# Placement of the gate-bias matmul in the routing stage of a block-FFT convolution plus top-1 MoE kernel with hand-written semaphores

A Trainium2 kernel in raw Bass, reviewed for correctness before it was run.

## The reference

~~~python
import numpy as np
import jax
import jax.numpy as jnp
def _softmax(x, axis=-1):
    return jax.nn.softmax(x, axis=axis)
def _gelu(x):
    return jax.nn.gelu(x, approximate=True)
def _silu(x):
    return jax.nn.silu(x)
def _sigmoid(x):
    return jax.nn.sigmoid(x)
def _layernorm(x, axis=-1, eps=1e-05):
    m = jnp.mean(x, axis=axis, keepdims=True)
    v = jnp.var(x, axis=axis, keepdims=True)
    return (x - m) / jnp.sqrt(v + eps)
def _scatter_add(tgt, idx, src, axis=0):
    return tgt.at[idx].add(src)
def _segment_sum(src, seg, n):
    return jax.ops.segment_sum(src, seg, n)
kernel_name = 'mk_seq_preln_d1_jaxref_r8_d2c7a4'
def setup_inputs(seed: int=0):
    np.random.seed(seed)
    _w = jnp.asarray
    def _L0_attn_setup():
        import jax, jax.numpy as jnp
        import numpy as np
        key = jax.random.key(seed)
        kx, kt = jax.random.split(key)
        b, n, d = (4, 512, 128)
        x = jax.random.normal(kx, (b, n, d), dtype=jnp.float32)
        t = jax.random.normal(kt, (n, d), dtype=jnp.float32)
        return {'x': x, 't': t}
    _L0_attn_in = _L0_attn_setup()
    def _L0_ffn_setup():
        import jax, jax.numpy as jnp
        import numpy as np
        D = 128
        N_EXP = 8
        TOP_K = 1
        key = jax.random.key(seed)
        ks = jax.random.split(key, 7)
        s = 0.02
        return {'x': jax.random.normal(ks[0], (4, 256, D), jnp.float32), 'gate_w': jax.random.normal(ks[1], (D, N_EXP), jnp.float32) * s, 'gate_b': jnp.zeros((N_EXP,), jnp.float32), 'w1': jax.random.normal(ks[2], (N_EXP, D, 4 * D), jnp.float32) * s, 'b1': jnp.zeros((N_EXP, 4 * D), jnp.float32), 'w2': jax.random.normal(ks[3], (N_EXP, 4 * D, D), jnp.float32) * s, 'b2': jnp.zeros((N_EXP, D), jnp.float32)}
    _L0_ffn_in = _L0_ffn_setup()
    _d = {'L0_attn_x': _L0_attn_in['x'], 'L0_attn_t': _L0_attn_in['t'], 'L0_ffn_gate_w': _L0_ffn_in['gate_w'], 'L0_ffn_gate_b': _L0_ffn_in['gate_b'], 'L0_ffn_w1': _L0_ffn_in['w1'], 'L0_ffn_b1': _L0_ffn_in['b1'], 'L0_ffn_w2': _L0_ffn_in['w2'], 'L0_ffn_b2': _L0_ffn_in['b2']}
    _x0 = _d['L0_attn_x']
    _d['L0_attn_x'] = jax.random.normal(jax.random.fold_in(jax.random.key(seed), 1), (4, 512, 128), dtype=_x0.dtype)
    del _x0
    return _d
def reference(L0_attn_x, L0_attn_t, L0_ffn_gate_w, L0_ffn_gate_b, L0_ffn_w1, L0_ffn_b1, L0_ffn_w2, L0_ffn_b2):
    def _L0_attn_ref(x, t):
        import jax, jax.numpy as jnp
        import numpy as np
        b, n, d = x.shape
        L = 2 * n
        xf = jnp.fft.rfft(x.astype(jnp.float32), n=L, axis=1)
        tf = jnp.fft.rfft(t.astype(jnp.float32), n=L, axis=0)
        y = jnp.fft.irfft(xf * tf[None], n=L, axis=1)[:, :n, :]
        return y.astype(x.dtype)
    def _L0_ffn_ref(x, gate_w, gate_b, w1, b1, w2, b2):
        import jax, jax.numpy as jnp
        import numpy as np
        D = 128
        N_EXP = 8
        TOP_K = 1
        b, s, d = x.shape
        xf = x.reshape(-1, d)
        logits = xf @ gate_w + gate_b
        pb = jax.nn.softmax(logits, axis=-1)
        _, idx = jax.lax.top_k(pb, TOP_K)
        sel = jnp.any(idx[:, :, None] == jnp.arange(N_EXP)[None, None, :], axis=1)
        weights = pb * sel
        def expert_step(acc, params):
            w1e, b1e, w2e, b2e, wgt = params
            h = jax.nn.gelu(xf @ w1e + b1e, approximate=False)
            y = h @ w2e + b2e
            return (acc + wgt[:, None] * y, None)
        out0 = jnp.zeros_like(xf)
        out, _ = jax.lax.scan(expert_step, out0, (w1, b1, w2, b2, weights.T))
        return out.reshape(b, s, d)
    x = L0_attn_x
    x = x + _L0_attn_ref(_layernorm(x, axis=-1), L0_attn_t)
    x = x + _L0_ffn_ref(_layernorm(x, axis=-1), L0_ffn_gate_w, L0_ffn_gate_b, L0_ffn_w1, L0_ffn_b1, L0_ffn_w2, L0_ffn_b2)
    return x
_drawn_inputs = setup_inputs
def setup_inputs(seed=0):
    import zlib
    import numpy as np
    out = dict(_drawn_inputs(seed))
    spreads = {'L0_ffn_gate_b': (0.0, 0.8), 'L0_ffn_b1': (0.0, 0.8), 'L0_ffn_b2': (0.0, 2.0)}
    factors = {'L0_ffn_gate_w': 8.0, 'L0_ffn_w1': 8.0, 'L0_ffn_w2': 8.0}
    for name, (base, spread) in spreads.items():
        noise = np.random.default_rng([zlib.crc32(name.encode()), seed]).standard_normal(out[name].shape)
        drawn = base * np.exp(spread * noise) if base else spread * noise
        out[name] = jnp.asarray(drawn.astype(out[name].dtype))
    for name, factor in factors.items():
        out[name] = (out[name] * factor).astype(out[name].dtype)
    return out
~~~

## The kernel before

This version failed with a data race:

~~~text
PsumBankConflict: PSUM bank conflict (core 0): PE WRITE(ps) and the earlier DVE READ(ps) both use PSUM bank 0, partitions 0-31, and nothing orders them: the earlier instruction is DVE instruction #83 and engine PE is only synchronized with DVE instructions through #81. Two engines may not access one 2048-byte PSUM bank within the same 32-partition quadrant at the same time, reads included and whether or not their bytes overlap (here partitions 0-127 on DVE and 0-127 on PE): the bank is one single-ported RAM per partition and the hardware does not arbitrate. On trn2 the NEFF runs to completion and NRT reports TRAINIUM_NC_ERROR_TYPE_PSUM_COLLISION (NRT_EXEC_COMPLETED_WITH_ERR, code 1004), a colliding read can return corrupted data and a colliding Activation or DVE write is mostly dropped; measured for every pairing of a PE write, an Activation read or write and a DVE read or write in one block, clean across quadrants and across banks. Order the two with a semaphore wait, or put them on different banks. (neuron-cc's scheduler fences such pairs, in a pass concourse does not run; Tile serializes the accesses to each PSUM bank.)
Prior Instruction I-1758 : DVE TensorTensor wait:S[y_conv]>=1 out=[dt.float32@rows_set:[[2112, 128], [132, 4], [1, 128]]] in=[dt.float32@x_sb_set:[[2048, 128], [256, 4], [1, 128]], dt.float32@ps_set:[[4096, 128], [1, 512]]] op=AluOpType.add  update:S[dve_step]++1
[cut]
~~~

~~~python
from contextlib import ExitStack
import concourse.bass as bass
from concourse import mybir
P = 128
ALU = mybir.AluOpType
ACT = mybir.ActivationFunctionType
F32 = mybir.dt.float32
I32 = mybir.dt.int32
U32 = mybir.dt.uint32
AX_X = mybir.AxisListType.X
B, N, D = 4, 512, 128
BLK = 2
S = N // BLK // P
KT = N // 2 // P
G = BLK * B * S
NE = 8
FF = 512
C = FF // P
TILES = G + NE - 1
EPS = 1e-5
ROW = D + 4
RSTD, NMR, WGT, TOK = D, D + 1, D + 2, D + 3
REGION = B * N + P
BLANK = NE * REGION
HG = G // BLK
NOB = 4
M_ID, M_RANK, M_ALT, M_PICK, M_CARRY = 0, P, 2 * P, 2 * P + 2, 2 * P + 2 + NE * HG
M_IOTA = M_CARRY + NE * HG
M_REG = M_IOTA + TILES * NE
M_COLS = M_REG + NE
def build(nc, x, taps, gate_w, gate_b, w1, b1, w2, b2, fwd, inv, misc, tok, out):
    with ExitStack() as ctx:
        def sb(name, shape, dt=F32):
            return ctx.enter_context(nc.sbuf_tensor(name, shape, dt))
        def sem(name):
            return ctx.enter_context(nc.semaphore(name))
        x_sb = sb("x_sb", [P, BLK, B, S, D])
        xn = sb("xn", [P, BLK, S, B, D])
        t_sb = sb("t_sb", [P, BLK, S, D])
        fwd_sb = sb("fwd_sb", [P, S, KT, 2, P])
        inv_sb = sb("inv_sb", [P, KT, 2, S, P])
        misc_sb = sb("misc_sb", [P, M_COLS])
        ones_sb = sb("ones_sb", [P, P])
        tok_sb = sb("tok_sb", [P, G], I32)
        gw_sb = sb("gw_sb", [P, NE])
        gb_sb = sb("gb_sb", [P, NE])
        w1_sb = sb("w1_sb", [P, NE, FF])
        w2_sb = sb("w2_sb", [P, NE, C, D])
        b1_sb = sb("b1_sb", [P, NE, C])
        b2_sb = sb("b2_sb", [P, NE, D])
        st = sb("st", [P, G, 6])
        mv = sb("mv", [P, G, 2])
        var = sb("var", [P, G])
        half = sb("half", [P, G])
        rstd = sb("rstd", [P, G])
        nmr = sb("nmr", [P, G])
        ts = sb("ts", [P, KT, BLK, 2, D])
        k0i = sb("k0i", [P, KT, 2, D])
        k1r = sb("k1r", [P, KT, D])
        k1i = sb("k1i", [P, KT, 2, D])
        pr = sb("pr", [P, KT, 3, 2, 2, N])
        ya = sb("ya", [P, KT, BLK, 2, N])
        rows = sb("rows", [P, G, ROW])
        xT = sb("xT", [P, G, P])
        df, ex, sc, oh, cum, pos = (sb(n, [P, NE, HG]) for n in ("df", "ex", "sc", "oh", "cum", "pos"))
        m8 = sb("m8", [P, 3, HG])
        first = sb("first", [P, BLK + 1, NE])
        cnt = sb("cnt", [P, NE])
        cnti = sb("cnti", [P, 2, NE], I32)
        ends = sb("ends", [P, 3, NE])
        freei = sb("freei", [P, NE], I32)
        slot = sb("slot", [P, G], U32)
        cmp = sb("cmp", [P, 3, TILES, NE])
        ecnt = sb("ecnt", [P, 2, TILES])
        eidx = sb("eidx", [P, TILES], I32)
        tfirst = sb("tfirst", [P, TILES], I32)
        blank = sb("blank", [P, ROW])
        xs = sb("xs", [P, TILES, ROW])
        xsn = sb("xsn", [P, 2, D])
        xsT = sb("xsT", [P, 2, P])
        wst = sb("wst", [P, 2, C, P])
        hT = sb("hT", [P, 2, C, P])
        yb = sb("yb", [P, 2, D])
        ob = sb("ob", [P, NOB, D])
        ib = sb("ib", [P, NOB, 1], U32)
        warm = sb("warm", [P, 2])
        ps = ctx.enter_context(nc.psum_tensor("ps", [P, 8, 512], F32))
        scratch = nc.dram_tensor("scratch", [BLANK + P, ROW], F32)
        x_in = [[sem(f"x_in{k}{h}") for h in range(2)] for k in range(BLK)]
        t_in, fwd_in, inv_in, misc_in, tok_in = (sem(n) for n in ("t_in", "fwd_in", "inv_in", "misc_in", "tok_in"))
        gate_in, w1_in, w2_in, b1_in, b2_in = (sem(n) for n in ("gate_in", "w1_in", "w2_in", "b1_in", "b2_in"))
        dve_step = sem("dve_step")
        pool_step = sem("pool_step")
        ones_set = sem("ones_set")
        half_set = sem("half_set")
        blank_set, blank_out = sem("blank_set"), sem("blank_out")
        free_row, region_set = sem("free_row"), sem("region_set")
        var_done, rstd_done, nmr_done = sem("var_done"), sem("rstd_done"), sem("nmr_done")
        xn_act, xn_dve = sem("xn_act"), sem("xn_dve")
        t_spec, t_copied, k0_done = sem("t_spec"), sem("t_copied"), sem("k0_done")
        x_spec, prods, y_spec, y_conv = sem("x_spec"), sem("prods"), sem("y_spec"), sem("y_conv")
        sums = sem("sums")
        tok_set = sem("tok_set")
        xt_psum, xt_done, logits = sem("xt_psum"), sem("xt_done"), sem("logits")
        df_done, ex_done, oh_done, cum_done, ranked = (sem(n) for n in ("df_done", "ex_done", "oh_done", "cum_done", "ranked"))
        free_done, blanks_out, tfirst_done = sem("free_done"), sem("blanks_out"), sem("tfirst_done")
        eidx_done, slot_done, rows_out = sem("eidx_done"), sem("slot_done"), sem("rows_out")
        xs_in = [sem(f"xs_in{n}") for n in range(TILES)]
        xsn_done, xsT_psum, xsT_done = sem("xsn_done"), sem("xsT_psum"), sem("xsT_done")
        wst_done, h_psum, h_done = sem("wst_done"), sem("h_psum"), sem("h_done")
        y_psum, yb_done, o_done = sem("y_psum"), sem("yb_done"), sem("o_done")
        o_out = [sem(f"o_out{n}") for n in range(NOB)]
        xng = xn.rearrange("p k s b d -> p (k s b) d")
        ident = misc_sb[:, M_ID:M_ID + P]
        rank_w = misc_sb[:, M_RANK:M_RANK + P]
        alt, nalt = misc_sb[:, M_ALT:M_ALT + 1], misc_sb[:, M_ALT + 1:M_ALT + 2]
        pick = misc_sb[:, M_PICK:M_PICK + NE * HG]
        carry = misc_sb[:, M_CARRY:M_CARRY + NE * HG]
        iota = misc_sb[0:1, M_IOTA:M_REG].rearrange("p (t e) -> p t e", e=NE)
        region = misc_sb[:, M_REG:M_COLS]
        lg_ps = ps[:, 0, 0:NE * HG]
        rank_ps = ps[:, 1, 0:NE * HG]
        tot_ps = ps[:, 1, NE * HG:NE * HG + NE]
        def x_group(g):
            k, s, b = g // HG, g // B % S, g % B
            return x_sb[:, k, b, s, :]
        def halves(a, k, h):
            return a.rearrange("p (k s h b) -> p k h s b", k=BLK, s=S, h=2)[:, k, h]
        def flat(a):
            return a.rearrange("p e g -> p (e g)")
        def by_group(a):
            return a.rearrange("p e g -> p g e")
        def all_e(a):
            return a.unsqueeze(1).to_broadcast([P, NE, HG])
        block = ctx.enter_context(nc.Block())
        @block.sync
        def _(sp):
            xv = x.rearrange("b (k p s) d -> k p b (s d)", k=BLK, s=S)
            def load_x(k, h):
                sp.dma_start(x_sb[:, k, 2 * h:2 * h + 2].rearrange("p b s d -> p b (s d)"),
                             xv[k, :, 2 * h:2 * h + 2, :]).then_inc(x_in[k][h], 16)
            load_x(0, 0)
            sp.dma_start(fwd_sb.rearrange("p a b c d -> p (a b c d)"), fwd).then_inc(fwd_in, 16)
            load_x(0, 1)
            load_x(1, 0)
            load_x(1, 1)
            sp.dma_start(inv_sb.rearrange("p a b c d -> p (a b c d)"), inv).then_inc(inv_in, 16)
            sp.dma_start(w1_sb[:], w1.rearrange("e d f -> d e f")).then_inc(w1_in, 16)
            sp.dma_start(w2_sb.rearrange("p e c d -> p e (c d)"),
                         w2.rearrange("e (p c) d -> p e (c d)", c=C)).then_inc(w2_in, 16)
            sp.wait_ge(blank_set, 2)
            sp.dma_start(scratch[BLANK:BLANK + P, :], blank[:]).then_inc(blanks_out, 16)
            sp.wait_ge(free_done, 1)
            for e in range(NE):
                r = sp.value_load(freei[0:1, e:e + 1], min_val=0, max_val=BLANK - P)
                sp.dma_start(scratch[bass.ds(r, P), :], blank[:]).then_inc(blanks_out, 16)
            sp.wait_ge(tfirst_done, 1)
            sp.wait_ge(blanks_out, 16 * (NE + 1))
            sp.wait_ge(rows_out, 16 * G)
            for t in range(TILES):
                r = sp.value_load(tfirst[0:1, t:t + 1], min_val=0, max_val=BLANK)
                sp.dma_start(xs[:, t, :], scratch[bass.ds(r, P), :]).then_inc(xs_in[t], 16)
        @block.scalar
        def _(act):
            act.dma_start(t_sb.rearrange("p k s d -> p k (s d)"),
                          taps.rearrange("(k p s) d -> p k (s d)", k=BLK, s=S)).then_inc(t_in, 16)
            act.dma_start(misc_sb[:], misc).then_inc(misc_in, 16)
            act.dma_start(tok_sb[:], tok).then_inc(tok_in, 16)
            act.dma_start(gw_sb[:], gate_w).then_inc(gate_in, 16)
            act.dma_start(gb_sb[0:1, :], gate_b.partition_broadcast(1)).then_inc(gate_in, 16)
            act.dma_start(b1_sb[:], b1.rearrange("e (p c) -> p e c", c=C)).then_inc(b1_in, 16)
            act.dma_start(b2_sb.rearrange("p e d -> p (e d)"),
                          b2.rearrange("e d -> (e d)").partition_broadcast(P)).then_inc(b2_in, 16)
            def normalize(src, g, scale, bias):
                nc.scalar.activation(xng[:, g, :], src, ACT.Identity, bias=bias, scale=scale).then_inc(xn_act, 1)
            for k in range(BLK):
                for h in range(2):
                    act.wait_ge(nmr_done, 2 * k + h + 1)
                    for g in range(k * HG + 2 * h, k * HG + 2 * h + 2):
                        normalize(x_group(g), g, rstd[:, g:g + 1], nmr[:, g:g + 1])
                    if k == 0 and h == 1:
                        for kt in range(KT):
                            act.wait_ge(t_spec, kt + 1)
                            nc.scalar.activation(ts[:, kt].rearrange("p k r d -> p (k r d)"), ps[:, 6 + kt, :],
                                                 ACT.Copy).then_inc(t_copied, 1)
            def gate_exp(k):
                act.wait_ge(df_done, k + 1)
                nc.scalar.activation(flat(ex), flat(df), ACT.Exp).then_inc(ex_done, 1)
            act.wait_ge(x_spec, 3 * BLK * KT)
            for c in range(BLK * S):
                if c == S:
                    gate_exp(0)
                act.wait_ge(nmr_done, 2 * BLK + c + 1)
                for g in range(B * c, B * c + 2):
                    normalize(rows[:, g, 0:D], g, rows[:, g, RSTD:RSTD + 1], rows[:, g, NMR:NMR + 1])
                act.wait_ge(xt_psum, c + 1)
                nc.scalar.activation(xT[:, B * c:B * c + B, :].rearrange("p g d -> p (g d)"),
                                     ps[:, 4 + c, :], ACT.Copy).then_inc(xt_done, 1)
            gate_exp(1)
            act.wait_ge(half_set, 1)
            nc.scalar.activation(warm[:, 0:1], half[:, 0:1], ACT.Gelu)
            act.wait_ge(b1_in, 16)
            act.wait_ge(eidx_done, 1)
            def step(t, par):
                e = act.value_load(eidx[0:1, t:t + 1], min_val=0, max_val=NE - 1)
                act.wait_ge(h_psum, t + 1)
                if t >= 2:
                    act.wait_ge(y_psum, t - 1)
                for c in range(C):
                    last = nc.scalar.activation(hT[:, par % 2, c, :], ps[:, 2 + par % 2, c * P:(c + 1) * P], ACT.Gelu,
                                                bias=b1_sb[:, bass.ds(e, 1), c])
                last.then_inc(h_done, 1)
            for t in range(TILES):
                step(t, t % 4)
        @block.gpsimd
        def _(pool):
            nc.gpsimd.memset(ones_sb[:], 1.0).then_inc(ones_set, 1)
            nc.gpsimd.memset(half[:], -0.5).then_inc(half_set, 1)
            nc.gpsimd.memset(blank[:, 0:TOK], 0.0).then_inc(blank_set, 1)
            nc.gpsimd.memset(blank.bitcast(I32)[:, TOK:TOK + 1], B * N).then_inc(blank_set, 1)
            pool.wait_ge(half_set, 1)
            for k in range(BLK):
                for h in range(2):
                    pool.wait_ge(var_done, 2 * k + h + 1)
                    nc.gpsimd.tensor_tensor(halves(rstd, k, h), halves(var, k, h), halves(half, k, h), ALU.pow
                                            ).then_inc(rstd_done, 1)
            for kt in range(KT):
                pool.wait_ge(t_copied, kt + 1)
                nc.gpsimd.tensor_scalar(k0i[:, kt, 0, :], ts[:, kt, 0, 1, :], -1.0, 1.0, ALU.mult, ALU.mult).then_inc(k0_done, 1)
                nc.gpsimd.tensor_scalar(k0i[:, kt, 1, :], ts[:, kt, 0, 1, :], 1.0, 1.0, ALU.mult, ALU.mult).then_inc(k0_done, 1)
            pool.wait_ge(tok_in, 16)
            nc.gpsimd.tensor_copy(rows.bitcast(I32)[:, :, TOK], tok_sb[:]).then_inc(tok_set, 1)
            for n, (kt, term) in enumerate(((0, 0), (1, 0), (0, 1), (1, 1))):
                pool.wait_ge(prods, n + 1)
                nc.gpsimd.tensor_tensor(ya[:, kt, term], pr[:, kt, term, 0], pr[:, kt, term, 1], ALU.add
                                        ).then_inc(y_spec if term == 0 else sums, 1)
            pool.wait_ge(prods, 5)
            nc.gpsimd.tensor_tensor(pr[:, 0, 2, 0], pr[:, 0, 2, 0], pr[:, 0, 2, 1], ALU.add).then_inc(sums, 1)
            def inv_sqrt(c):
                pool.wait_ge(var_done, 2 * BLK + c + 1)
                g0, g1 = B * c, B * c + B
                nc.gpsimd.tensor_tensor(rows[:, g0:g1, RSTD], var[:, g0:g1], half[:, g0:g1], ALU.pow).then_inc(rstd_done, 1)
            def scatter(g):
                nc.gpsimd.indirect_dma_start(
                    out=scratch.ap(), out_offset=bass.IndirectOffsetOnAxis(ap=slot[:, g:g + 1], axis=0),
                    in_=rows[:, g, :], in_offset=None).then_inc(rows_out, 16)
            pool.wait_ge(tok_set, 1)
            inv_sqrt(0)
            inv_sqrt(1)
            inv_sqrt(2)
            inv_sqrt(3)
            for g in range(G):
                if g % HG == 0:
                    pool.wait_ge(slot_done, g // HG + 1)
                scatter(g)
            for t in range(TILES):
                pool.wait_ge(o_done, t + 1)
                nc.gpsimd.indirect_dma_start(
                    out=out, out_offset=bass.IndirectOffsetOnAxis(ap=ib[:, t % NOB, :], axis=0),
                    in_=ob[:, t % NOB, :], in_offset=None, bounds_check=B * N - 1, oob_is_err=False
                ).then_inc(o_out[t % NOB], 16)
            for n in range(NOB):
                pool.wait_ge(o_out[n], 16 * len(range(n, TILES, NOB)))
        @block.vector
        def _(dve):
            done = [0]
            def link(ins):
                done[0] += 1
                ins.then_inc(dve_step, 1)
                dve.wait_ge(dve_step, done[0])
            def stats(groups, src, v, m):
                for g in groups:
                    last = nc.vector.bn_stats(st[:, g, :], src(g))
                link(last)
                for g in groups:
                    last = nc.vector.bn_aggr(mv[:, g, :], st[:, g, :])
                link(last)
                nc.vector.tensor_scalar(v, m, EPS, None, ALU.add).then_inc(var_done, 1)
            def normalize(g, src, scale, bias):
                nc.vector.tensor_scalar(xng[:, g, :], src, scale, bias, ALU.mult, ALU.add).then_inc(xn_dve, 1)
            means = mv[:, :, 0]
            def stats_x(k, h):
                dve.wait_ge(x_in[k][h], 16)
                stats([k * HG + s * B + 2 * h + b for s in range(S) for b in range(2)], x_group,
                      halves(var, k, h), halves(mv[:, :, 1], k, h))
            def normalize_x(k, h):
                n = 2 * k + h + 1
                dve.wait_ge(rstd_done, n)
                for s in range(S):
                    last = nc.vector.scalar_tensor_tensor(halves(nmr, k, h)[:, s], halves(means, k, h)[:, s], -1.0,
                                                          halves(rstd, k, h)[:, s], ALU.mult, ALU.mult)
                last.then_inc(nmr_done, 1)
                dve.wait_ge(nmr_done, n)
                for g in range(k * HG + B + 2 * h, k * HG + B + 2 * h + 2):
                    normalize(g, x_group(g), rstd[:, g:g + 1], nmr[:, g:g + 1])
            stats_x(0, 0)
            normalize_x(0, 0)
            stats_x(0, 1)
            stats_x(1, 0)
            normalize_x(0, 1)
            stats_x(1, 1)
            normalize_x(1, 0)
            normalize_x(1, 1)
            def k1_prep():
                dve.wait_ge(misc_in, 16)
                for kt in range(KT):
                    dve.wait_ge(t_copied, kt + 1)
                    nc.vector.scalar_tensor_tensor(k1r[:, kt, :], ts[:, kt, 0, 1, :], nalt, ts[:, kt, 1, 0, :], ALU.mult, ALU.add)
                    nc.vector.scalar_tensor_tensor(k1i[:, kt, 0, :], ts[:, kt, 0, 0, :], nalt, ts[:, kt, 1, 1, :],
                                                   ALU.mult, ALU.subtract)
                    link(nc.vector.scalar_tensor_tensor(k1i[:, kt, 1, :], ts[:, kt, 0, 0, :], alt, ts[:, kt, 1, 1, :],
                                                        ALU.mult, ALU.add))
            def times(kt, term, b0=0, b1=B):
                if term == 2:
                    spec = ps[:, 4 + 2 * kt:6 + 2 * kt, :]
                else:
                    spec = ps[:, b0 + kt, :].rearrange("p (r n) -> p r n", r=2)
                spec = spec.rearrange("p r (b d) -> p r b d", d=D)
                re = k1r[:, kt] if term == 1 else ts[:, kt, 0, 0, :]
                im = k1i[:, kt] if term == 1 else k0i[:, kt]
                to = pr[:, kt, term, :, :, b0 * D:b1 * D].rearrange("p n r (b d) -> p n r b d", d=D)
                nc.vector.tensor_tensor(to[:, 0], spec, re.unsqueeze(1).unsqueeze(1).to_broadcast([P, 2, b1 - b0, D]), ALU.mult)
                return nc.vector.tensor_tensor(to[:, 1], spec[:, ::-1], im.unsqueeze(2).to_broadcast([P, 2, b1 - b0, D]),
                                               ALU.mult)
            k1_prep()
            dve.wait_ge(k0_done, 2 * KT)
            for h in range(2):
                for kt in range(KT):
                    dve.wait_ge(x_spec, 4 * h + 2 * kt + 2)
                    last = times(kt, 0, 2 * h, 2 * h + 2)
                    if h:
                        last.then_inc(prods, 1)
            for kt in range(KT):
                times(kt, 1, 0, 2)
                times(kt, 1, 2, 4).then_inc(prods, 1)
            for kt in range(KT):
                dve.wait_ge(x_spec, 10 + 2 * kt)
                times(kt, 2).then_inc(prods, 1)
            dve.wait_ge(prods, 6)
            nc.vector.tensor_tensor(pr[:, 1, 2, 0], pr[:, 1, 2, 0], pr[:, 1, 2, 1], ALU.add).then_inc(sums, 1)
            dve.wait_ge(sums, 4)
            for kt in range(KT):
                nc.vector.tensor_tensor(ya[:, kt, 1], ya[:, kt, 1], pr[:, kt, 2, 0], ALU.add).then_inc(y_spec, 1)
            dve.wait_ge(gate_in, 32)
            nc.vector.tensor_copy(first[:, 0], region).then_inc(region_set, 1)
            dve.wait_ge(region_set, 1)
            def stats_x1(k, s):
                c = k * S + s
                g0 = B * c
                dve.wait_ge(y_conv, c + 1)
                link(nc.vector.tensor_tensor(rows[:, g0:g0 + B, 0:D], x_sb[:, k, :, s, :],
                                             ps[:, c, :].rearrange("p (b d) -> p b d", d=D), ALU.add))
                stats(range(g0, g0 + B), lambda g: rows[:, g, 0:D], var[:, g0:g0 + B], mv[:, g0:g0 + B, 1])
            def normalize_x1(k, s):
                c = k * S + s
                g0, n = B * c, 2 * BLK + c + 1
                dve.wait_ge(rstd_done, n)
                nc.vector.scalar_tensor_tensor(rows[:, g0:g0 + B, NMR], mv[:, g0:g0 + B, 0], -1.0, rows[:, g0:g0 + B, RSTD],
                                               ALU.mult, ALU.mult).then_inc(nmr_done, 1)
                dve.wait_ge(nmr_done, n)
                for g in range(g0 + 2, g0 + B):
                    normalize(g, rows[:, g, 0:D], rows[:, g, RSTD:RSTD + 1], rows[:, g, NMR:NMR + 1])
            def choose(k):
                lg_v = lg_ps.rearrange("p (e g) -> p e g", g=HG)
                dve.wait_ge(logits, k + 1)
                link(nc.vector.tensor_reduce(m8[:, 0], by_group(lg_v), AX_X, ALU.max))
                nc.vector.tensor_tensor(df[:], lg_v, all_e(m8[:, 0]), ALU.subtract).then_inc(df_done, 1)
                dve.wait_ge(df_done, k + 1)
                link(nc.vector.scalar_tensor_tensor(flat(sc), flat(df), 0.0, pick, ALU.is_ge, ALU.mult))
                link(nc.vector.tensor_reduce(m8[:, 1], by_group(sc), AX_X, ALU.max))
                nc.vector.tensor_tensor(oh[:], sc[:], all_e(m8[:, 1]), ALU.is_equal).then_inc(oh_done, 1)
                dve.wait_ge(oh_done, k + 1)
                nc.vector.tensor_tensor_scan(flat(cum), carry, flat(oh), 0.0, ALU.mult, ALU.add).then_inc(cum_done, 1)
            def place(k):
                h0, h1 = k * HG, (k + 1) * HG
                dve.wait_ge(ex_done, k + 1)
                link(nc.vector.tensor_reduce(m8[:, 2], by_group(ex), AX_X, ALU.add))
                nc.vector.reciprocal(rows[:, h0:h1, WGT], m8[:, 2])
                dve.wait_ge(ranked, k + 1)
                link(nc.vector.tensor_tensor(pos[:], rank_ps.rearrange("p (e g) -> p e g", g=HG), oh[:], ALU.mult))
                link(nc.vector.tensor_reduce(m8[:, 1], by_group(pos), AX_X, ALU.add))
                nc.vector.tensor_copy(slot[:, h0:h1], m8[:, 1]).then_inc(slot_done, 1)
                nc.vector.tensor_tensor(first[:, k + 1], first[:, k], tot_ps, ALU.add).then_inc(free_row, 1)
            stats_x1(0, 0)
            stats_x1(0, 1)
            normalize_x1(0, 0)
            normalize_x1(0, 1)
            stats_x1(1, 0)
            stats_x1(1, 1)
            choose(0)
            normalize_x1(1, 0)
            place(0)
            normalize_x1(1, 1)
            choose(1)
            place(1)
            dve.wait_ge(free_row, BLK)
            nc.vector.tensor_copy(freei[0:1, :], first[0:1, BLK]).then_inc(free_done, 1)
            link(nc.vector.tensor_tensor(cnt[0:1, :], first[0:1, BLK], region[0:1, :], ALU.subtract))
            link(nc.vector.tensor_scalar(cnti[0:1, 0], cnt[0:1, :], float(P - 1), None, ALU.add))
            link(nc.vector.tensor_scalar(cnti[0:1, 1], cnti[0:1, 0], 7, None, ALU.logical_shift_right))
            link(nc.vector.tensor_tensor_scan(ends[0:1, 0], ones_sb[0:1, 0:NE], cnti[0:1, 1], 0.0, ALU.mult, ALU.add))
            link(nc.vector.tensor_tensor(ends[0:1, 1], ends[0:1, 0], cnti[0:1, 1], ALU.subtract))
            def per_tile(a):
                return a.unsqueeze(1).to_broadcast([1, TILES, NE])
            nc.vector.tensor_tensor(cmp[0:1, 0], per_tile(ends[0:1, 0]), iota, ALU.is_le)
            nc.vector.tensor_tensor(cmp[0:1, 1], per_tile(ends[0:1, 1]), iota, ALU.is_le)
            link(nc.vector.tensor_tensor(cmp[0:1, 2], iota, per_tile(ends[0:1, 1]), ALU.subtract))
            nc.vector.tensor_reduce(ecnt[0:1, 0], cmp[0:1, 0], AX_X, ALU.add)
            nc.vector.tensor_tensor(cmp[0:1, 1], cmp[0:1, 1], cmp[0:1, 0], ALU.subtract)
            link(nc.vector.scalar_tensor_tensor(cmp[0:1, 2], cmp[0:1, 2], float(P), per_tile(region[0:1, :]),
                                                ALU.mult, ALU.add))
            link(nc.vector.scalar_tensor_tensor(cmp[0:1, 2], cmp[0:1, 2], float(-BLANK), cmp[0:1, 1], ALU.add, ALU.mult))
            nc.vector.tensor_scalar(eidx[0:1, :], ecnt[0:1, 0], float(NE - 1), None, ALU.min).then_inc(eidx_done, 1)
            link(nc.vector.tensor_reduce(ecnt[0:1, 1], cmp[0:1, 2], AX_X, ALU.add))
            nc.vector.tensor_scalar(tfirst[0:1, :], ecnt[0:1, 1], float(BLANK), None, ALU.add).then_inc(tfirst_done, 1)
            dve.wait_ge(eidx_done, 1)
            dve.wait_ge(w1_in, 16)
            dve.wait_ge(b2_in, 16)
            def finish(t, par):
                e = dve.value_load(eidx[0:1, t:t + 1], min_val=0, max_val=NE - 1)
                dve.wait_ge(y_psum, t + 1)
                nc.vector.tensor_tensor(yb[:, par % 2, :].unsqueeze(1), ps[:, 4 + par % 2, 0:D].unsqueeze(1),
                                        b2_sb[:, bass.ds(e, 1), :], ALU.add).then_inc(yb_done, 1)
                if t >= NOB:
                    dve.wait_ge(o_out[par], (t - par) * (16 // NOB))
                nc.vector.tensor_copy(ib[:, par, :], xs.bitcast(U32)[:, t, TOK:TOK + 1])
                dve.wait_ge(yb_done, t + 1)
                nc.vector.scalar_tensor_tensor(ob[:, par, :], yb[:, par % 2, :], xs[:, t, WGT:WGT + 1], xs[:, t, 0:D],
                                               ALU.mult, ALU.add).then_inc(o_done, 1)
            def step(t, par):
                if t >= 1:
                    finish(t - 1, (par - 1) % 4)
                if t + 3 < TILES:
                    u = t + 3
                    dve.wait_ge(xs_in[u], 16)
                    if u >= 2:
                        dve.wait_ge(xsT_psum, u - 1)
                    nc.vector.tensor_scalar(xsn[:, u % 2, :], xs[:, u, 0:D], xs[:, u, RSTD:RSTD + 1], xs[:, u, NMR:NMR + 1],
                                            ALU.mult, ALU.add).then_inc(xsn_done, 1)
                if 0 <= t + 2 < TILES:
                    u = t + 2
                    e = dve.value_load(eidx[0:1, u:u + 1], min_val=0, max_val=NE - 1)
                    if u >= 2:
                        dve.wait_ge(h_psum, u - 1)
                    nc.vector.tensor_copy(wst[:, par % 2], w1_sb[:, bass.ds(e, 1), :].rearrange("p e (q c) -> p (e c) q", c=C)
                                          ).then_inc(wst_done, 1)
                    dve.wait_ge(xsT_psum, u + 1)
                    nc.vector.tensor_copy(xsT[:, par % 2, :], ps[:, par % 2, 0:P]).then_inc(xsT_done, 1)
            for t in range(-3, TILES + 1):
                step(t, t % 4)
        @block.tensor
        def _(pe):
            def transform(dst, kt, ri, rhs):
                for s in range(S):
                    last = nc.tensor.matmul(dst, fwd_sb[:, s, kt, ri, :], rhs[s], start=(s == 0), stop=(s == S - 1))
                return last
            pe.wait_ge(fwd_in, 16)
            pe.wait_ge(t_in, 16)
            for kt in range(KT):
                for k in range(BLK):
                    for ri in range(2):
                        q = (2 * k + ri) * D
                        last = transform(ps[:, 6 + kt, q:q + D], kt, ri, [t_sb[:, k, s, :] for s in range(S)])
                last.then_inc(t_spec, 1)
            for k, b0, b1 in ((0, 0, 2), (0, 2, 4), (1, 0, 4)):
                pe.wait_ge(xn_act, k * B + b1)
                pe.wait_ge(xn_dve, k * B + b1)
                for kt in range(KT):
                    for ri in range(2):
                        if k:
                            to = ps[:, 4 + 2 * kt + ri, :]
                        else:
                            to = ps[:, b0 + kt, ri * 2 * D:(ri + 1) * 2 * D]
                        if k and kt:
                            pe.wait_ge(t_copied, ri + 1)
                        transform(to, kt, ri, [xn[:, k, s, b0:b1, :] for s in range(S)]
                                  ).then_inc(x_spec, 1)
            pe.wait_ge(inv_in, 16)
            pe.wait_ge(prods, 4)
            for k in range(BLK):
                pe.wait_ge(y_spec, 2 * k + 2)
                for s in range(S):
                    for kt in range(KT):
                        for ri in range(2):
                            last = nc.tensor.matmul(ps[:, S * k + s, :], inv_sb[:, kt, ri, s, :], ya[:, kt, k, ri, :],
                                                    start=(kt == 0 and ri == 0), stop=(kt == KT - 1 and ri == 1))
                    last.then_inc(y_conv, 1)
            pe.wait_ge(misc_in, 16)
            pe.wait_ge(gate_in, 32)
            pe.wait_ge(ones_set, 1)
            pe.wait_ge(prods, 6)
            lg_v = lg_ps.rearrange("p (e g) -> p g e", g=HG)
            for k in range(BLK):
                if k:
                    pe.wait_ge(slot_done, 1)
                nc.tensor.matmul(lg_v, ones_sb[0:1, :], gb_sb[0:1, :].unsqueeze(1).to_broadcast([1, HG, NE]),
                                 start=True, stop=False)
                for s in range(S):
                    c = k * S + s
                    pe.wait_ge(xn_act, HG + 2 * (c + 1))
                    pe.wait_ge(xn_dve, HG + 2 * (c + 1))
                    for b in range(B):
                        last = nc.tensor.transpose(ps[:, 4 + c, b * P:(b + 1) * P], xng[:, B * c + b, :], ident)
                    last.then_inc(xt_psum, 1)
                    pe.wait_ge(xt_done, c + 1)
                    for b in range(B):
                        last = nc.tensor.matmul(lg_v[:, s * B + b, :], xT[:, B * c + b, :], gw_sb[:], start=False,
                                                stop=(s == S - 1 and b == B - 1))
                last.then_inc(logits, 1)
                pe.wait_ge(free_row if k else region_set, 1)
                nc.tensor.matmul(rank_ps.rearrange("p (e g) -> p e g", g=HG), ones_sb[0:1, :],
                                 first[0:1, k].unsqueeze(2).to_broadcast([1, NE, HG]), start=True, stop=False)
                pe.wait_ge(oh_done, k + 1)
                nc.tensor.matmul(rank_ps, rank_w, flat(oh), start=False, stop=False)
                pe.wait_ge(cum_done, k + 1)
                nc.tensor.matmul(rank_ps, ones_sb[:], flat(cum), start=False, stop=True)
                nc.tensor.matmul(tot_ps, ones_sb[:], cum[:, :, HG - 1], start=True, stop=True).then_inc(ranked, 1)
            pe.wait_ge(w2_in, 16)
            pe.wait_ge(eidx_done, 1)
            pe.wait_ge(free_done, 1)
            def step(t, par):
                if t + 2 < TILES:
                    u = t + 2
                    pe.wait_ge(xsn_done, u + 1)
                    if u >= 2:
                        pe.wait_ge(xsT_done, u - 1)
                    nc.tensor.transpose(ps[:, par % 2, 0:P], xsn[:, par % 2, :], ident).then_inc(xsT_psum, 1)
                if 0 <= t + 1 < TILES:
                    u = t + 1
                    pe.wait_ge(xsT_done, u + 1)
                    pe.wait_ge(wst_done, u + 1)
                    if u >= 2:
                        pe.wait_ge(h_done, u - 1)
                    for c in range(C):
                        last = nc.tensor.matmul(ps[:, 3 - par % 2, c * P:(c + 1) * P], wst[:, 1 - par % 2, c, :],
                                                xsT[:, 1 - par % 2, :], start=True, stop=True)
                    last.then_inc(h_psum, 1)
                if t >= 0:
                    e = pe.value_load(eidx[0:1, t:t + 1], min_val=0, max_val=NE - 1)
                    pe.wait_ge(h_done, t + 1)
                    if t >= 2:
                        pe.wait_ge(yb_done, t - 1)
                    for c in range(C):
                        last = nc.tensor.matmul(ps[:, 4 + par % 2, 0:D], hT[:, par % 2, c, :], w2_sb[:, bass.ds(e, 1), c, :],
                                                start=(c == 0), stop=(c == C - 1))
                    last.then_inc(y_psum, 1)
            for t in range(-2, TILES):
                step(t, t % 4)
_INS = ['L0_attn_x', 'L0_attn_t', 'L0_ffn_gate_w', 'L0_ffn_gate_b', 'L0_ffn_w1', 'L0_ffn_b1', 'L0_ffn_w2', 'L0_ffn_b2']
def _constants(np):
    L = 2 * N // BLK
    k = np.arange(L // 2)
    n = np.arange(N // BLK)
    th = 2 * np.pi * np.outer(n, k + 0.5) / L
    f = np.stack([np.cos(th), -np.sin(th)], 1)
    fwd = f.reshape(P, S, 2, KT, P).transpose(0, 1, 3, 2, 4)
    inv = (f * (2.0 / L)).reshape(P, S, 2, KT, P).transpose(4, 3, 2, 1, 0)
    misc = np.zeros((P, M_COLS))
    misc[:, M_ID:M_ID + P] = np.eye(P)
    misc[:, M_RANK:M_RANK + P] = np.triu(np.ones((P, P)), 1) - 1
    misc[:, M_ALT] = 1 - 2 * (np.arange(P) % 2)
    misc[:, M_ALT + 1] = -misc[:, M_ALT]
    misc[:, M_PICK:M_CARRY] = np.repeat(np.arange(NE, 0, -1), HG)
    misc[:, M_CARRY:M_IOTA] = np.tile(np.arange(HG) > 0, NE)
    misc[:, M_IOTA:M_REG] = np.repeat(np.arange(TILES), NE)
    misc[:, M_REG:] = np.arange(NE) * REGION
    kk, ss, bb = np.meshgrid(np.arange(BLK), np.arange(S), np.arange(B), indexing="ij")
    tok = (bb * N + kk * (N // BLK) + ss).reshape(1, G) + S * np.arange(P)[:, None]
    return (fwd.reshape(P, -1).astype(np.float32), inv.reshape(P, -1).astype(np.float32),
            misc.astype(np.float32), tok.astype(np.int32))
def kernel(**inputs):
    import numpy as _np
    import concourse.bacc as _bacc
    from concourse import mybir as _mybir
    from concourse.bass_utils import run_bass_kernel_spmd as _run
    nc = _bacc.Bacc("TRN2", target_bir_lowering=False, num_devices=1)
    arrays, args = {}, []
    named = [(n, _np.ascontiguousarray(inputs[n])) for n in _INS]
    named += list(zip(("fwd", "inv", "misc", "tok"), map(_np.ascontiguousarray, _constants(_np))))
    for name, a in named:
        arrays[f"in_{name}_dram"] = a
        args.append(nc.dram_tensor(f"in_{name}_dram", a.shape, _mybir.dt.from_np(a.dtype), kind="ExternalInput").ap())
    out = nc.dram_tensor("out_0_dram", (B * N, D), _mybir.dt.float32, kind="ExternalOutput").ap()
    build(nc, *args, out)
    r = _run(nc, [arrays], core_ids=[0])
    return r.results[0]["out_0_dram"].reshape(B, N, D)
~~~

## The change

The logits of the expert gate accumulate in PSUM bank 0, which earlier held the first inverse-transform result that VectorE adds to x. The change issues the bias matmul that opens each logits group inside the `s` loop, at `s == 0`, behind the waits on `xn_act` and `xn_dve`. Those waits already imply that VectorE has consumed the convolution result in bank 0, so the bank can be reused without a new semaphore. The arithmetic of the logits is unchanged: bias first with `start=True`, then one accumulating matmul per token group.

~~~diff
--- before.py
+++ after.py
@@ -492,14 +492,15 @@
             lg_v = lg_ps.rearrange("p (e g) -> p g e", g=HG)
             for k in range(BLK):
                 if k:
                     pe.wait_ge(slot_done, 1)
-                nc.tensor.matmul(lg_v, ones_sb[0:1, :], gb_sb[0:1, :].unsqueeze(1).to_broadcast([1, HG, NE]),
-                                 start=True, stop=False)
                 for s in range(S):
                     c = k * S + s
                     pe.wait_ge(xn_act, HG + 2 * (c + 1))
                     pe.wait_ge(xn_dve, HG + 2 * (c + 1))
+                    if s == 0:
+                        nc.tensor.matmul(lg_v, ones_sb[0:1, :], gb_sb[0:1, :].unsqueeze(1).to_broadcast([1, HG, NE]),
+                                         start=True, stop=False)
                     for b in range(B):
                         last = nc.tensor.transpose(ps[:, 4 + c, b * P:(b + 1) * P], xng[:, B * c + b, :], ident)
                     last.then_inc(xt_psum, 1)
                     pe.wait_ge(xt_done, c + 1)
~~~

## The check

The check is the build for the chip, then a run in the instruction-level simulator with its race detector on. The run must end, and the outputs must be finite and agree with the reference within bounds. The ways it can end:

A. it passes
B. a data race: two accesses to the same memory (SBUF, PSUM or DRAM) that nothing orders, a PSUM bank conflict among them
C. a semaphore race: a wait that different increments can meet, or an increment or clear that is not ordered with a wait and can change what the wait sees
D. deadlock or hang: instructions wait on each other for ever, whether the build finds the cycle, the simulator stops, or the run times out
E. NaN or inf turns up in an output or on the way
F. wrong values: finite, but they differ from the reference by more than the check allows
G. a read of memory that was never written or still holds another tile's data, or an access out of bounds
H. the build refuses the kernel: no space, an operand or instruction that the hardware rules do not allow, or a check of the builder such as low-precision accumulation
I. the chip stops the program with an error

## The review, before the run

Constants: G=16, HG=8, S=2, B=4, KT=2, TILES=23.

**Bank 0, k=0 (the reported conflict).** VectorE reads bank 0 in `stats_x1(0, 0)`, and that add is wrapped in `link(...)`, so VectorE itself waits for it. The bias matmul now follows `pe.wait_ge(xn_dve, HG + 2 * (c + 1))`, which is 10 for c=0. The four `normalize_x` calls give 8 increments. Numbers 9 and 10 come only from `normalize_x1(0, 0)`, which VectorE issues after both `stats_x1(0, 0)` and `stats_x1(0, 1)`. PE is therefore ordered after the read. Only VectorE increments this semaphore.

**Bank 0, k=1.** `choose(0)` reads the logits twice. `pe.wait_ge(slot_done, 1)` still precedes the loop, and `slot_done` is raised in `place(0)`, after those reads.

**Bank 1.** The k=0 rank matmul comes after the c=1 wait (`xn_dve` at 12), past the bank 1 read in `stats_x1(0, 1)`. For k=1, `free_row` >= 1 is raised by the add that reads `tot_ps`, the last reader. The `start=True` of `tot_ps` clears the bank's written bits only after the rank group is complete.

**Banks 4–7.** The transposes follow `pe.wait_ge(prods, 6)`, so the reads of `times(kt, 2)` are done. ScalarE's tap copies were ordered earlier by `t_copied`. Each `xT` copy is awaited through `xt_done`.

**Accumulation.** The bias matmul is still the first write of the logits group and covers all 64 columns. The transposes now between it and the accumulating matmuls go to bank 4+c, so they clear no bits in bank 0.

**Deadlock.** Nothing waits on the bias matmul by itself; only `logits` is consumed.
- k=0 needs `normalize_x1(0, 0)` and `(0, 1)`, which precede `choose(0)`.
- ScalarE's `gate_exp(0)` needs `df_done` from `choose(0)`.
- `place(0)` needs `ranked` and `ex_done`, both available without k=1 work.
- PE at c=2 needs `xn_dve` 14, from `normalize_x1(1, 0)`, before `place(0)`. c=3 needs 16, from `normalize_x1(1, 1)`, after it. ScalarE reaches both through `nmr_done` 7 and 8.

There is no cycle.

**Buffer reuse in routing.**
- `oh` and `cum` are rewritten in `choose(1)`, after `place(0)` waited on `ranked`.
- `df` is rewritten after `ex_done`.
- `ex` is rewritten after `df_done` 2.
- The second write of `xng` follows `x_spec` 12 on both writers.

**Expert loop.**
- PE enters after `eidx_done` and `free_done`, past all VectorE reads of banks 0–3.
- Transposes alternate banks 0/1 behind `xsT_done` >= u-1.
- Hidden results use banks 2/3 behind `h_done` >= u-1.
- Outputs use banks 4/5 behind `yb_done` >= t-1.
- `wst` and `xsT` are rewritten behind `h_psum` >= u-1, `hT` behind `y_psum` >= t-1, and `xsn` behind `xsT_psum` >= u-1.
- `ob` and `ib` wait for `(t - par) * 4`, which is 16 per earlier use of the slot.

**DRAM.** Routed rows end where the blank rows begin, and REGION holds 2048+128 rows, so these writes are disjoint. SP gathers only after `blanks_out` 144 and `rows_out` 256. Every gathered row has been written. Padding tokens carry index 2048, which `bounds_check` drops.

**Shared semaphores.** `y_spec` counts GpSimd and VectorE, but VectorE's two increments follow `sums` 4, which GpSimd reaches only after its own two. `gate_in` and `sums` are awaited at their full totals.

**Numerics.** The rank formula gives first row + earlier groups + lower partitions. The half-block shift, i·(-1)^k·T0 + T1, matches `k1r` and `k1i`. Operands and their order are unchanged. A near-tie in top-1 remains a small exposure.

**Least trust.** The bank 0 handover relies on transitive ordering through `xn_dve` and `slot_done`, with no semaphore of its own. With the counts above it holds. The stage after it could not be vouched for by the previous run, which stopped at the conflict.

Chances: A 88%, B 5%, C 1%, D 1%, E 0.5%, F 3%, G 0.5%, H 0.5%, I 0.5%.

Forecast: A.

## The result

The version passed the check.

## Why

**Bank 0, first half (k=0).** VectorE reads the first convolution result in `stats_x1(0, 0)`. The tool's prior instruction matches that add: it waits for `y_conv` >= 1, adds `x_sb` to `ps` and writes `rows`. The report says PE was synchronized with VectorE only through #81. That fits PE's last VectorE dependency before the old matmul, the second `ya` add behind `pe.wait_ge(y_spec, 2 * k + 2)`. The `first` copy and then the bank 0 add would be #82 and #83.

The only change is that the bias matmul now stands below two waits. For c=0, `pe.wait_ge(xn_dve, HG + 2 * (c + 1))` asks for 10. The four `normalize_x` calls give 8, and the next two increments come from `normalize_x1(0, 0)`. VectorE issues that after the add, which it awaited through `link(...)`.

The other wait gives the same order. `xn_act` >= 10 needs ScalarE past `act.wait_ge(nmr_done, 2 * BLK + c + 1)`, that is 5, and the fifth `nmr_done` also comes from `normalize_x1(0, 0)`. The earlier run decides this point: the same matmul above the waits failed, and below them the version passed.

**Bank 0, second half (k=1).** `choose(0)` reads the logits twice. `pe.wait_ge(slot_done, 1)` covers both reads, because `place(0)` follows `choose(0)` on VectorE. In the new position `xn_dve` >= 14 covers them as well, because `normalize_x1(1, 0)` also follows `choose(0)`. No run shows which of the two would suffice alone.

**The guard `if s == 0:`.** The matmul sits in a loop of two trips and has `start=True` over all 64 logit columns. On a chip, without the guard, the second trip would overwrite the first four groups of the half with the bias alone, so their expert choice would follow from the bias alone (not run).

**Transposes inside the open group.** The transposes at s=0 and s=1 follow the bias matmul while the logits group in bank 0 is open, as they did before the edit; PE's order of instructions is the same and only the waits stand elsewhere. They write `ps[:, 4 + c, ...]`, so banks 4 to 7. The PSUM page of the Trainium skill says a clearing write resets the written bits of its own bank only, so the bias in bank 0 keeps its bits. On a chip, a transpose into other columns of bank 0 with that flag would let the next gate matmul overwrite instead of add (not run).

**Bank 1.** The rank matmul for k=0 comes after the same waits, and the bank 1 read in `stats_x1(0, 1)` precedes `normalize_x1(0, 0)` on VectorE. For k=1, `pe.wait_ge(free_row if k else region_set, 1)` is met by the add that reads `tot_ps`, the last reader of that bank.

**Deadlock.** No wait was added, removed or moved relative to another wait. An instruction that nothing awaits by itself moved later on PE, still ahead of the matmul that raises `logits`. That adds no edge that could close a cycle.

**Not settled.** The pass covers the later stages as one whole: the expert loop, the scatters and the gathers. It does not isolate the line that protects each of them. It does not show how close any top-1 choice came to a tie, nor what other inputs would do.

## On a chip

A simulator pass does not measure the chip's own activation results: the Trainium skill's ScalarE page gives table-based `exp` a measured error of up to 165 ULP for inputs in [1, 2), and up to 187 computed from the tables over [-10, 10], and nothing shown says how the simulator evaluates `Exp`, `Gelu` or GpSimd's `pow`. The bank handover rests on semaphore waits in the code rather than on timing, so no collision is expected there, but no chip run is shown.

## The review in hindsight

The review was right, and the deciding step was the count of 10 against 8 on `xn_dve`. It showed that the last two increments can only come from `normalize_x1(0, 0)`, after the add that the tool had named.

Two places were looser than the code allows. The review names `slot_done` as part of the fragile handover for k=1, although `xn_dve` >= 14 also lies behind `choose(0)` on VectorE. For k=0 it rests on `xn_dve` alone, although `xn_act` >= 10 gives the same order through `nmr_done` 5. Each handover of bank 0 therefore has at least two covers, which makes the place named as least trustworthy firmer than stated.

It also did not work out what the `if s == 0:` guard prevents on the second trip. That was a new way in which the edit could have given wrong values on a chip. The review's word "now" about the transposes is also off: PE issued them between the bias matmul and the gate matmuls before the edit too.

## What to carry to other kernels

When a PSUM bank passes from one engine's read to another engine's write, find a wait in front of the write whose count can only be reached after the read has completed, and work that count out from all earlier increments. An existing wait may already carry the order, so moving the write below it can fix a conflict without a new semaphore. When a `start=True` matmul moves into a loop, check that it runs once per accumulation group and that clearing writes placed between it and its accumulating matmuls go to other banks or other quadrants.
